# A change to a kernel

A Trainium2 kernel in raw Bass. Each change is traced through the code before it is run; then its result is given, and at the end why.

## The inputs

From the reference program:

~~~python
kernel_name = 'mk_gnn_preln_d2_gnn_r8_570a43'
~~~

The reference program's inputs, by name, type and shape:

~~~text
x: float32 [6250, 160]
src: int32 [100000]
dst: int32 [100000]
edge_attr_16: float32 [100000, 16]
edge_attr_4: float32 [100000, 4]
node_vec1: float32 [6250, 1]
L0_gnn_wm000: float32 [64, 1, 64]
L0_gnn_wm011: float32 [64, 1, 32]
L0_gnn_wm101: float32 [32, 1, 32]
L0_gnn_wm110: float32 [32, 1, 64]
L0_gnn_lm0: float32 [64, 64]
L0_gnn_lm1: float32 [32, 32]
L0_gnn_wu000: float32 [64, 64, 64]
L0_gnn_wu011: float32 [64, 32, 32]
L0_gnn_wu101: float32 [32, 64, 32]
L0_gnn_wu110: float32 [32, 32, 64]
L0_gnn_lu0: float32 [64, 64]
L0_gnn_lu1: float32 [32, 32]
L1_gnn_W_ss: float32 [64, 64]
L1_gnn_W_sv: float32 [64, 32]
L1_gnn_W_vs: float32 [32, 32]
L1_gnn_W_vv: float32 [32, 64]
L1_gnn_W_rad: float32 [160, 16]
L1_gnn_b_rad: float32 [160]
L1_gnn_L_s: float32 [64, 64]
L1_gnn_L_v: float32 [32, 32]
~~~

## The kernel

This version passes the check below. Parts that the changes do not touch are left out, as marked.

~~~python
from contextlib import ExitStack
import concourse.bass as bass
from concourse import mybir
import numpy as np
P = 128
N, E = 6250, 100000
F, S, V = 160, 64, 32
NB = -(-N // P)
NBE = NB + NB % 2
NN = NB * P
EC = -(-E // P)
EN = EC * P
SW = 2 * P
SLOTS, RSLOTS = 4, 8
W = (EN + NB * (SW - 1)) // SW
W = -(-W // RSLOTS) * RSLOTS
TURNS = W // RSLOTS
Q = -(-W // P)
R0, R1 = 8, 32
CH = 17
PIECES = EC // CH
assert PIECES * CH == EC and PIECES % 2 == 0
A0 = F + F + 3 * S + 3 * V
HALF = A0 // 2
TM = V + 3 * V
TW = TM + F
KC = -(-A0 // P)
WB = 0
WT = KC * F
WU = WT + 2 * TM
WF = WU + F
WG = WF + 2 * F
WZ = WG + F
W110 = WZ + S
WS = W110 + 8 * S
C_ID, C_TRI, C_ONE, C_IOTA, C_WIN = 0, P, 2 * P, 3 * P, 4 * P
CW = 4 * P + Q
EPS = 1e-5
def program(nc, xin, rec0, rec1, key0, key1, wsmall, wscale, wbig, const, out):
    f32, i32 = mybir.dt.float32, mybir.dt.int32
    ALU, ACT, AX = mybir.AluOpType, mybir.ActivationFunctionType, mybir.AxisListType
    ds = bass.ds
    ctx = ExitStack()
    with ctx:
        ctx.enter_context(nc.allow_non_contiguous_dma(reason="short tables"))
        def sb(name, shape, dt=f32):
            return ctx.enter_context(nc.sbuf_tensor(name, shape, dt))
        def sem(name):
            return ctx.enter_context(nc.semaphore(name))
        hD = nc.dram_tensor("h_rows", [NN, F], f32).ap()
        tD = nc.dram_tensor("t_rows", [NN, TW], f32).ap()
        x2D = nc.dram_tensor("x2_rows", [NN, F], f32).ap()
        posD = [nc.dram_tensor(f"pos{l}", [P, EC], i32).ap() for l in range(2)]
        eD = [nc.dram_tensor(f"sorted{l}", [EN + SW, r], i32).ap() for l, r in ((0, R0), (1, R1))]
        tabD = [nc.dram_tensor(f"windows{l}", [2, Q * P], i32).ap() for l in range(2)]
        baseD = [nc.dram_tensor(f"bases{l}", [1, Q * P], f32).ap() for l in range(2)]
        acc = sb("acc", [P, NB * A0])
        acc1 = acc[:, 0:NB * F]
        hS = sb("hS", [P, NB, F])
        RW = 9600
        room = sb("room", [P, RW])
        ws = sb("ws", [P, WS])
# ... lines 63 to 70 left out
        ps = ctx.enter_context(nc.psum_tensor("ps", [P, 8, 512], f32))
        ident, tri, ones, iota = (cst[:, c:c + P] for c in (C_ID, C_TRI, C_ONE, C_IOTA))
        at = [0]
        def early(words):
            at[0] += words
            return acc[:, at[0] - words:at[0]]
# ... lines 77 to 102 left out
        sent = [[sem(f"sent{l}{h}") for h in range(2)] for l in range(2)]
        tab_in = sem("tab_in")
        pool_go = sem("pool_go")
        rec_in = [[sem(f"rec_in{l}{s}") for s in range(RSLOTS)] for l in range(2)]
        row_in = [[sem(f"row_in{l}{s}") for s in range(SLOTS)] for l in range(2)]
        key_done = [sem(f"key_done{l}") for l in range(2)]
        scaled = [sem(f"scaled{l}") for l in range(2)]
        built = [sem(f"built{l}") for l in range(2)]
        summed = [sem(f"summed{l}") for l in range(2)]
        added = [sem(f"added{l}") for l in range(2)]
        attr_t, attr_c, gate_mm, gate_done = sem("attr_t"), sem("attr_c"), sem("gate_mm"), sem("gate_done")
        z_in, z_sum, v_add, z_t, z_t_sb, z_mm = sem("z_in"), sem("z_sum"), sem("v_add"), sem("z_t"), sem("z_t_sb"), sem("z_mm")
        msg = sem("msg")
        wbig_in, u_x_in = sem("wbig_in"), sem("u_x_in")
        agg_c, agg_t, agg_t_sb, agg_mm, agg_sb = sem("agg_c"), sem("agg_t"), sem("agg_t_sb"), sem("agg_mm"), sem("agg_sb")
        h_t, h_t_sb, z1_mm, z1_used = sem("h_t"), sem("h_t_sb"), sem("z1_mm"), sem("z1_used")
        u_norm, u_fin, g_made = sem("u_norm"), sem("u_fin"), sem("g_made")
        w000_scaled = sem("w000_scaled")
        z0_prod, z0_t, z0_t_sb, z0_mm = sem("z0_prod"), sem("z0_t"), sem("z0_t_sb"), sem("z0_mm")
        g_done, g_t, g_t_sb = sem("g_done"), sem("g_t"), sem("g_t_sb")
        y_done, u_var, u_std, h2_done = sem("y_done"), sem("u_var"), sem("u_std"), sem("h2_done")
        h2_kept, h2_t, h2_t_sb, t_mm, t_sb = sem("h2_kept"), sem("h2_t"), sem("h2_t_sb"), sem("t_mm"), sem("t_sb")
        u_dve = sem("u_dve")
        u_t_out, u_x2_out = sem("u_t_out"), sem("u_x2_out")
        f_x_in, f_pe, f_act, f_dve, f_out = sem("f_x_in"), sem("f_pe"), sem("f_act"), sem("f_dve"), sem("f_out")
        xu = room[:, 0:SLOTS * 2 * A0].rearrange("p (s c f) -> p s c f", s=SLOTS, c=2)
        oh = room[:, SLOTS * 2 * A0:SLOTS * 2 * (A0 + P)].rearrange("p (s c f) -> p s c f", s=SLOTS, c=2)
        at[0] = 0
        def part(words):
            at[0] += words
            assert at[0] <= RW
            return room[:, at[0] - words:at[0]]
        tb = part(SLOTS * 2 * TW).rearrange("p (s c f) -> p s c f", s=SLOTS, c=2)
        oh1 = part(4 * 2 * P).rearrange("p (s c f) -> p s c f", s=4, c=2)
        sc = part(2 * 2 * 192).rearrange("p (s c f) -> p s c f", s=2, c=2)
        mg = part(4 * 2 * F).rearrange("p (s c f) -> p s c f", s=4, c=2)
        gt = part(4 * 2 * F).rearrange("p (s c f) -> p s c f", s=4, c=2)
        zq, vq = (part(2 * 3 * V).rearrange("p (c v d) -> p c v d", c=2, d=3) for _ in range(2))
        atr = part(2 * P).rearrange("p (s f) -> p s f", s=2)
        zT = part(2 * 2 * P).rearrange("p (s f) -> p s f", s=2)
        at[0] = 0
        w000 = part(S * S // 2)
        w1x1 = part(V * V)
        mb = part(3 * 512)
        pz = part(3 * 512)
        gT = part(1024)
        aT = part(KC * P)
        ab = aT[:, 0:A0]
        cat = part(P)
        aS = [part(F) for _ in range(2)]
        catT = [part(P) for _ in range(2)]
        x1T = [part(P) for _ in range(2)]
        xb, y = part(F), part(F)
        cT = [acc[:, A0:A0 + 512], part(512)]
        o1, o1s = acc[:, 0:12 * V], acc[:, 12 * V:15 * V]
        st6, mv, jk = (acc[:, 17 * V + o:17 * V + o + k] for o, k in ((0, 6), (8, 4), (12, 1)))
        rwf = rw1.rearrange("p s r -> p (s r)").bitcast(f32)
        hT, hb = rwf[:, 0:2 * P], rwf[:, 2 * P:2 * P + F]
        x1b = rw0.rearrange("p s c r -> p (s c r)").bitcast(f32)[:, 0:3 * V]
        tS = base[:, 0:TW]
        fh, fT, fo, fx = (room[:, k * 512:k * 512 + n] for k, n in ((0, F), (1, 2 * P), (2, F), (3, F)))
        def loop(eng, n0, n1):
            return eng.Fori(n0, n1)
        def window_turns(eng, one):
            for s in range(RSLOTS):
                one(0, s)
            with loop(eng, 1, TURNS - 1) as it:
                for s in range(RSLOTS):
                    one(it, s)
            for s in range(RSLOTS):
                one(TURNS - 1, s)
        def at_least(eng, sem, value):
            if not isinstance(value, int) or value > 0:
                eng.wait_ge(sem, value)
        def pairs(eng, node):
            node(0, 0, first=True)
            node(1, 1)
            with loop(eng, 1, (NB - 1) // 2) as i:
                node(i * 2, 0)
                node(i * 2 + 1, 1)
            for b in range((NB - 1) // 2 * 2, NB):
                node(b, b % 2)
        block = ctx.enter_context(nc.Block())
        def send(sp, l):
            r, rec = ((R0, rec0), (R1, rec1))[l]
            sp.wait_ge(pos_stored, 16 * (l + 1))
            def one(j, h, first):
                k = j * 2 + h
                if not first:
                    sp.wait_ge(pos_stored, 16 * (l + 1))
                    sp.wait_ge(sent[l][h], j * (16 * CH))
                sp.dma_start(spos[:, h, :], posD[l][:, ds(k * CH, CH)]).then_inc(piece[l][h], 16)
                sp.dma_start(srec[:, h, 0:CH * r], rec[:, ds(k * (CH * r), CH * r)]).then_inc(piece[l][h], 16)
            for h in range(2):
                one(0, h, True)
            with loop(sp, 1, PIECES // 2) as j:
                for h in range(2):
                    one(j, h, False)
        def load_tables(sp, l):
            sp.wait_ge(tabs_stored, 48 * (l + 1))
            if l == 1:
                sp.wait_ge(added[0], W)
            sp.dma_start(tab[0:1, 0:W], tabD[l][0:1, 0:W]).then_inc(tab_in, 16)
            sp.dma_start(tab[0:1, W:2 * W], tabD[l][1:2, 0:W]).then_inc(tab_in, 16)
            sp.dma_start(base[:, :], baseD[l][0:1, 0:W].to_broadcast((P, W))).then_inc(tab_in, 16)
            sp.wait_ge(tab_in, 48 * (l + 1))
            sp.wait_ge(tail_stored, 32)
            for h in range(2):
                sp.wait_ge(sent[l][h], 16 * CH * (PIECES // 2))
        def windows(sp, l):
            r = (R0, R1)[l]
            def one(it, s):
                w = it * RSLOTS + s
                start = sp.value_load(tab[0:1, ds(w, 1)], min_val=0, max_val=EN)
                at_least(sp, (summed[0], msg)[l], (1, 2)[l] * (w - RSLOTS + 1))
                dst = rw0[:, s, :, :].rearrange("p c r -> p (c r)") if l == 0 else rw1[:, s, :]
                sp.dma_start(dst, eD[l][ds(start, SW), :].rearrange("(p c) r -> p (c r)", c=2)).then_inc(rec_in[l][s], 16)
            window_turns(sp, one)
        def nodes_io(sp):
            def rows(b):
                sp.wait_ge(t_sb, b + 1)
                sp.dma_start(tD[ds(b * P, P), :], tS).then_inc(u_t_out, 16)
            def one(b, first):
                if not first:
                    sp.wait_ge(y_done, b)
                sp.dma_start(xb, xin[ds(b * P, P), :]).then_inc(u_x_in, 16)
                if not first:
                    rows(b - 1)
                sp.wait_ge(y_done, b + 1)
                sp.dma_start(x2D[ds(b * P, P), :], y).then_inc(u_x2_out, 16)
            one(0, True)
            with loop(sp, 1, NB) as b:
                one(b, False)
            rows(NB - 1)
        @block.sync
        def _(sp):
            sp.dma_start(keys.bitcast(i32), key0).then_inc(in_key[0], 16)
            sp.dma_start(cst[:, :], const).then_inc(in_c, 16)
            sp.dma_start(xs, xin.rearrange("(b p) f -> p b f", p=P)).then_inc(in_x, 16)
            sp.dma_start(ws[:, :], wsmall).then_inc(in_ws, 16)
            sp.dma_start(scl, wscale).then_inc(in_ws, 16)
            sp.wait_ge(tail_ready, 3)
            for l, r in ((0, R0), (1, R1)):
                sp.dma_start(eD[l][EN:EN + SW, :].rearrange("(p c) r -> p (c r)", c=2),
                             tail[:, 0:2 * r]).then_inc(tail_stored, 16)
            for l in range(2):
                sp.wait_ge(pos_ready, l + 1)
                sp.dma_start(posD[l], posi.bitcast(i32)).then_inc(pos_stored, 16)
                sp.wait_ge(tabs_ready, l + 1)
                sp.dma_start(tabD[l][0, :].rearrange("(q p) -> p q", p=P), wsti).then_inc(tabs_stored, 16)
                sp.dma_start(tabD[l][1, :].rearrange("(q p) -> p q", p=P), wbi).then_inc(tabs_stored, 16)
                sp.dma_start(baseD[l][0, :].rearrange("(q p) -> p q", p=P), wbase).then_inc(tabs_stored, 16)
                if l == 0:
                    sp.dma_start(keys.bitcast(i32), key1).then_inc(in_key[1], 16)
                    sp.wait_ge(h_ready, 1)
                    sp.dma_start(hD.rearrange("(b p) f -> p b f", p=P), hS[:, :, :]).then_inc(h_stored, 16)
                    send(sp, 0)
            load_tables(sp, 0)
            windows(sp, 0)
            sp.wait_ge(summed[0], W)
            sp.dma_start(room[:, 0:S * S // 2 + V * V], wbig).then_inc(wbig_in, 16)
            nodes_io(sp)
            sp.wait_ge(u_t_out, 16 * NB)
            load_tables(sp, 1)
            windows(sp, 1)
            sp.wait_ge(u_x2_out, 16 * NB)
            def block_in(b, first):
                if not first:
                    sp.wait_ge(f_dve, b * 2)
                sp.dma_start(fx, x2D[ds(b * P, P), :]).then_inc(f_x_in, 16)
                sp.wait_ge(f_dve, (b + 1) * 2)
                sp.dma_start(out[ds(b * P, P), :], fo).then_inc(f_out, 16)
            sp.wait_ge(added[1], W)
            block_in(0, True)
            with loop(sp, 1, NB) as b:
                block_in(b, False)
            sp.wait_ge(f_out, 16 * NB)
        @block.gpsimd
        def _(pool):
            def scatter(l, load):
                r = (R0, R1)[l]
                def one(j, h):
                    pool.wait_ge(piece[l][h], (j + 1) * 32)
                    pool.sem_inc(pool_go, 1)
                    for k in range(CH):
                        nc.gpsimd.indirect_dma_start(
                            out=eD[l], out_offset=bass.IndirectOffsetOnAxis(ap=spos[:, h, k:k + 1], axis=0),
                            in_=srec[:, h, k * r:(k + 1) * r], in_offset=None).then_inc(sent[l][h], 16)
                if load:
                    def fetch(j, h, first):
                        k = j * 2 + h
                        if not first:
                            pool.wait_ge(sent[l][h], j * (16 * CH))
                        pool.dma_start(spos[:, h, :], posD[l][:, ds(k * CH, CH)]).then_inc(piece[l][h], 16)
                        pool.dma_start(srec[:, h, 0:CH * r], rec1[:, ds(k * (CH * r), CH * r)]).then_inc(piece[l][h], 16)
                    pool.wait_ge(pos_stored, 32)
                    for h in range(2):
                        pool.wait_ge(sent[0][h], 16 * CH * (PIECES // 2))
                    fetch(0, 0, True)
                    fetch(0, 1, True)
                    one(0, 0)
                    with loop(pool, 1, PIECES // 2) as j:
                        fetch(j, 0, False)
                        one(j - 1, 1)
                        fetch(j, 1, False)
                        one(j, 0)
                    one(PIECES // 2 - 1, 1)
                    for h in range(2):
                        pool.wait_ge(sent[l][h], 16 * CH * (PIECES // 2))
                else:
                    with loop(pool, 0, PIECES // 2) as j:
                        for h in range(2):
                            one(j, h)
            def gather(l):
                table = (hD, tD)[l]
                def one(it, s):
                    w = it * RSLOTS + s
                    pool.wait_ge(rec_in[l][s], (it + 1) * 16)
                    at_least(pool, (summed[0], v_add)[l], w - SLOTS + 1)
                    pool.sem_inc(pool_go, 1)
                    for c in range(2):
                        if l == 0:
                            dst, idx = xu[:, s % SLOTS, c, 0:F], rw0[:, s, c, 0:1]
                        else:
                            dst, idx = tb[:, s % SLOTS, c, :], rw1[:, s, c * R1:c * R1 + 1]
                        nc.gpsimd.indirect_dma_start(
                            out=dst, out_offset=None, in_=table,
                            in_offset=bass.IndirectOffsetOnAxis(ap=idx, axis=0)).then_inc(row_in[l][s % SLOTS], 16)
                window_turns(pool, one)
            scatter(0, False)
            pool.wait_ge(h_stored, 16)
            gather(0)
            scatter(1, True)
            pool.wait_ge(u_t_out, 16 * NB)
            pool.wait_ge(u_x2_out, 16 * NB)
            gather(1)
        @block.vector
        def _(dve):
            v = nc.vector
            class Steps:
                def __init__(self, s, start=0):
                    self.s, self.n, self.start = s, 0, start
                def inc(self, ins):
                    self.n += 1
                    ins.then_inc(self.s, 1)
                def link(self, ins):
                    self.inc(ins)
                    dve.wait_ge(self.s, self.start + self.n)
# ... lines 351 to 355 left out
            def ranks(l):
# ... lines 357 to 363 left out
                with loop(dve, 0, NBE) as b:
                    dve.wait_ge(dv_cnt[l], b + 1)
                    v.tensor_scalar(eq[0], blkf, iota[:, ds(b, 1)], 0.0, ALU.is_equal, ALU.add,
                                    accum_out=cnt[:, ds(b, 1)]).then_inc(dv_cnt[l], 1)
                dve.wait_ge(dv_cnt[l], NBE + 1)
                c.inc(v.memset(junk[:, 0:1], 0.0))
# ... lines 370 to 376 left out
                c.link(v.tensor_scalar(off, off, -1.0, None, ALU.add))
                v.tensor_scalar(eq[0], blkf, iota[:, 0:1], None, ALU.is_equal).then_inc(dv_rank[l], 1)
                with loop(dve, 0, NBE // 2) as j:
                    for h in range(2):
# ... lines 381 to 385 left out
                        dve.wait_ge(dv_rank[l], n + 1)
                        v.tensor_scalar(eq[1 - h], blkf, iota[:, ds(b + 1, 1)], None, ALU.is_equal).then_inc(dv_rank[l], 1)
                        v.copy_predicated(rank, eq[h].bitcast(i32), run[h]).then_inc(dv_rank[l], 1)
                dve.wait_ge(dv_rank[l], 3 * NBE + 1)
# ... lines 390 to 414 left out
            with loop(dve, 0, NB) as b:
                v.bn_stats(stats[:, ds(b, 1), :].rearrange("p b s -> p (b s)"),
                           xs[:, ds(b, 1), :].rearrange("p b s -> p (b s)")).then_inc(dv_bn, 1)
            dve.wait_ge(dv_bn, NB)
            me, mo, ve, vo = (stats[:, :, k:k + 1].rearrange("p b s -> p (b s)") for k in (1, 4, 2, 5))
# ... lines 420 to 428 left out
            def over(a):
                return a.rearrange("p (b o) -> p b o", o=1).to_broadcast((P, NB, F))
            c.link(v.tensor_tensor(hS[:, :, :], xs, over(mean), ALU.subtract))
            c.link(v.tensor_tensor(hS[:, :, :], hS[:, :, :], over(rstd), ALU.mult))
            v.tensor_scalar(hS[:, :, :], hS[:, :, :], 0.0, None, ALU.max).then_inc(h_ready, 1)
            ranks(1)
            dve.wait_ge(pos_stored, 32)
# ... lines 436 to 440 left out
            def rows_in(it, s):
                return (it * 2 + s // SLOTS + 1) * 32
            def one_hot(dst, s):
                return v.tensor_tensor(dst, iota.rearrange("p (o f) -> p o f", o=1).to_broadcast((P, 2, P)),
                                       keyf[:, s, :].rearrange("p (c o) -> p c o", o=1).to_broadcast((P, 2, P)), ALU.is_equal)
            def products(it, s):
                w, s4 = it * RSLOTS + s, s % SLOTS
                dve.wait_ge(row_in[0][s4], rows_in(it, s))
                dve.wait_ge(key_done[0], w + 1)
                one_hot(oh[:, s4, :, :], s).then_inc(built[0], 1)
                rr = rw0[:, s, :, 2:5].bitcast(f32)
                x0r = xu[:, s4, :, 2 * F:2 * F + 3 * S].rearrange("p c (k u) -> p c k u", k=3)
                v.tensor_tensor(x0r, xu[:, s4, :, 0:S].rearrange("p c (o u) -> p c o u", o=1).to_broadcast((P, 2, 3, S)),
                                rr.rearrange("p c (k o) -> p c k o", o=1).to_broadcast((P, 2, 3, S)), ALU.mult).then_inc(built[0], 1)
                x1r = xu[:, s4, :, 2 * F + 3 * S:A0].rearrange("p c (u k) -> p c u k", k=3)
                v.tensor_tensor(x1r, xu[:, s4, :, S:F].rearrange("p c (u k) -> p c u k", k=3),
                                rr.rearrange("p c (o k) -> p c o k", o=1).to_broadcast((P, 2, V, 3)), ALU.mult).then_inc(built[0], 1)
            def add(l, w, s):
                blk = dve.value_load(tab[0:1, ds(w + W, 1)], min_val=0, max_val=NB - 1)
                dve.wait_ge(summed[l], w + 1)
                at_least(dve, added[l], w)
                if l == 0:
                    a = acc[:, ds(blk * A0, A0)].rearrange("p (j f) -> p j f", j=2)
                    t = ps[:, 2 * (s % 2):2 * (s % 2) + 2, 0:HALF]
                else:
                    a, t = acc1[:, ds(blk * F, F)], ps[:, s % 2, 0:F]
                v.tensor_tensor(a, a, t, ALU.add).then_inc(added[l], 1)
            def edges0(it, s):
                products(it, s)
                if not (isinstance(it, int) and it == 0 and s == 0):
                    add(0, it * RSLOTS + s - 1, s - 1)
# ... lines 472 to 474 left out
            dve.wait_ge(wbig_in, 16)
            v.tensor_scalar(w000, w000, 5120.0 ** -0.5, None, ALU.mult).then_inc(w000_scaled, 1)
            U_DVE, U_FIN = 5, 7
            def finish(b, k, first=False):
                po = ps[:, 7, 0:F]
                if k == 0:
                    dve.wait_ge(u_x_in, (b + 1) * 16)
                    v.tensor_tensor(xb, xb, hS[:, ds(b, 1), :].rearrange("p b f -> p (b f)"), ALU.add).then_inc(u_fin, 1)
                elif k == 1:
                    dve.wait_ge(z0_mm, b * 8 + 8)
# ... lines 485 to 504 left out
                elif k == 5:
                    dve.wait_ge(u_fin, b * U_FIN + 7)
                    v.tensor_scalar(mv[:, 2:3], mv[:, 1:2], EPS, None, ALU.add).then_inc(u_var, 1)
            def normalised(b, k):
                if k == 0:
                    dve.wait_ge(u_std, b + 1)
                    v.reciprocal(mv[:, 3:4], mv[:, 2:3]).then_inc(u_norm, 1)
                elif k == 1:
                    dve.wait_ge(u_norm, b * 2 + 1)
                    v.tensor_scalar(hb, y, mv[:, 0:1], mv[:, 3:4], ALU.subtract, ALU.mult).then_inc(u_norm, 1)
                else:
                    dve.wait_ge(u_norm, b * 2 + 2)
                    v.tensor_scalar(hb, hb, 0.0, None, ALU.max).then_inc(h2_done, 1)
            def node(b, p, first=False):
                n = Steps(u_dve, b * U_DVE)
                def after(step):
                    dve.wait_ge(u_dve, n.start + step)
                x1 = hS[:, ds(b, 1), S:F].rearrange("p b (u k) -> p (b u) k", k=3)
                a1 = aS[p][:, S:F].rearrange("p (u k) -> p u k", k=3)
                def z0_product(j):
                    if j < 3:
                        dve.wait_ge(g_t, b * 2 + 2)
                    else:
                        dve.wait_ge(z0_t, b * 8 + j - 2)
                    v.tensor_tensor(pz[:, 512 * (j % 3):512 * (j % 3) + 512].rearrange("p (u v) -> p u v", v=S),
                                    hS[:, ds(b, 1), 8 * j:8 * j + 8].rearrange("p b (u o) -> p (b u) o", o=1).to_broadcast((P, 8, S)),
                                    aS[p][:, 0:S].rearrange("p (o v) -> p o v", o=1).to_broadcast((P, 8, S)),
                                    ALU.mult).then_inc(z0_prod, 1)
                def g_product(half):
                    if half:
                        dve.wait_ge(g_t, b * 2 + 1)
                    elif not first:
                        dve.wait_ge(z0_t, b * 8)
                    v.tensor_tensor(pz.rearrange("p (k u v) -> p k u v", k=3, v=V),
                                    x1[:, 16 * half:16 * half + 16, :].rearrange("p (u o) k -> p k u o", o=1).to_broadcast((P, 3, 16, V)),
                                    a1.rearrange("p (o v) k -> p k o v", o=1).to_broadcast((P, 3, 16, V)),
                                    ALU.mult).then_inc(g_made, 1)
                def g_sum(half):
                    dve.wait_ge(g_made, b * 2 + half + 1)
                    v.tensor_tensor(pz[:, 0:512], pz[:, 0:512], pz[:, 512:1024], ALU.add).then_inc(g_done, 1)
                def out1(u):
                    dve.wait_ge(z1_mm, b * 4 + u + 1)
                    if u:
                        after(u)
                    lo = 16 * (u // 2)
                    cf = (a1, x1)[u % 2][:, lo:lo + 16, :].rearrange("p (u o) k -> p k u o", o=1)
                    v.tensor_tensor(mb.rearrange("p (k j w) -> p k j w", k=3, w=V),
                                    ps[:, u % 2, :].rearrange("p (o j w) -> p o j w", o=1, w=V).to_broadcast((P, 3, 16, V)),
                                    cf.to_broadcast((P, 3, 16, V)), ALU.mult).then_inc(z1_used, 1)
                def out1_sum(u):
                    dve.wait_ge(z1_used, b * 4 + u + 1)
                    n.inc(v.tensor_reduce(o1[:, u * 3 * V:(u + 1) * 3 * V].rearrange("p (k w) -> p k w", k=3),
                                          mb.rearrange("p (k j w) -> p k w j", k=3, w=V), AX.X, ALU.add))
                def behind(part, k):
                    if not first:
                        part(b - 1, k)
# ... lines 561 to 602 left out
            dve.wait_ge(h2_kept, NB)
            c.link(v.memset(acc1, 0.0))
            def factors(it, s):
                w, s4, t2 = it * RSLOTS + s, s % SLOTS, s % 2
                ev = rw1[:, s, :].rearrange("p (c r) -> p c r", c=2)[:, :, 3:6].bitcast(f32)
                ev = ev.rearrange("p c (o d) -> p c o d", o=1).to_broadcast((P, 2, V, 3))
                dve.wait_ge(row_in[1][s4], rows_in(it, s))
                at_least(dve, z_sum, w)
                v.tensor_tensor(zq, tb[:, s4, :, TM + S:TW].rearrange("p c (v d) -> p c v d", d=3), ev, ALU.mult).then_inc(z_in, 1)
                at_least(dve, v_add, w)
                v.tensor_tensor(vq, tb[:, s4, :, 0:V].rearrange("p c (v o) -> p c v o", o=1).to_broadcast((P, 2, V, 3)),
                                ev, ALU.mult).then_inc(z_in, 1)
                dve.wait_ge(z_in, w * 2 + 1)
                at_least(dve, z_t, w - 1)
                v.tensor_reduce(sc[:, t2, :, 160:192], zq, AX.X, ALU.add).then_inc(z_sum, 1)
                dve.wait_ge(key_done[1], w + 1)
                at_least(dve, summed[1], w - 3)
                one_hot(oh1[:, s4, :, :], s).then_inc(built[1], 1)
                dve.wait_ge(z_in, w * 2 + 2)
                dve.wait_ge(scaled[1], (w + 1) * 2)
                v.tensor_tensor(mg[:, s4, :, S:F], vq.rearrange("p c v d -> p c (v d)"), sc[:, t2, :, 0:3 * V],
                                ALU.add).then_inc(v_add, 1)
            def gated(w, s):
                s4, t2 = s % SLOTS, s % 2
                dve.wait_ge(gate_done, w + 1)
                dve.wait_ge(z_mm, w + 1)
                v.tensor_tensor(mg[:, s4, :, 0:S], ps[:, 6 + t2, 0:2 * S].rearrange("p (c u) -> p c u", c=2),
                                gt[:, s4, :, 0:S], ALU.mult).then_inc(msg, 1)
                dve.wait_ge(v_add, w + 1)
                v.tensor_tensor(mg[:, s4, :, S:F], mg[:, s4, :, S:F], gt[:, s4, :, S:F], ALU.mult).then_inc(msg, 1)
            def edges1(it, s):
                w = it * RSLOTS + s
                start = isinstance(it, int) and it == 0
                factors(it, s)
                if not (start and s < 1):
                    gated(w - 1, s - 1)
                if not (start and s < 2):
                    add(1, w - 2, s - 2)
            window_turns(dve, edges1)
            gated(W - 1, W - 1)
            add(1, W - 2, W - 2)
            add(1, W - 1, W - 1)
            dve.wait_ge(added[1], W)
            def last(b, first):
                n = Steps(f_dve, b * 2)
                if not first:
                    dve.wait_ge(f_pe, (b - 1) * 2 + 1)
                a = acc1[:, ds(b * F, F)]
                h = hS[:, ds(b, 1), :].rearrange("p b f -> p (b f)")
                n.inc(v.tensor_tensor(fh, a, h, ALU.add))
                dve.wait_ge(f_x_in, (b + 1) * 16)
                dve.wait_ge(f_pe, b * 2 + 2)
                if not first:
                    dve.wait_ge(f_out, b * 16)
                n.inc(v.tensor_tensor(fo, ps[:, 7, 0:F], fx, ALU.add))
            last(0, True)
            with loop(dve, 1, NB) as b:
                last(b, False)
        @block.scalar
        def _(act):
            a = nc.scalar
            act.wait_ge(var_ready, 1)
            a.activation(tmpn, var, ACT.Sqrt).then_inc(std_ready, 1)
            def key(l, w, s, rec, turn):
                act.wait_ge(rec_in[l][s], (turn + 1) * 16)
                at_least(act, built[l], (3, 1)[l] * (w - RSLOTS + 1))
                a.activation(keyf[:, s, :], rec, ACT.Identity, bias=base[:, ds(w, 1)]).then_inc(key_done[l], 1)
            def dist(it, s):
                s4 = s % SLOTS
                key(0, it * RSLOTS + s, s, rw0[:, s, :, 1:2].rearrange("p c o -> p (c o)"), it)
                act.wait_ge(row_in[0][s4], (it * 2 + s // SLOTS + 1) * 32)
                for cc in range(2):
                    a.activation(xu[:, s4, cc, F:2 * F], xu[:, s4, cc, 0:F], ACT.Copy,
                                 scale=rw0[:, s, cc, 5:6].bitcast(f32)).then_inc(scaled[0], 1)
            act.wait_ge(tab_in, 48)
            window_turns(act, dist)
            def copy_sums(b, first=False):
                h = hS[:, ds(b, 1), :].rearrange("p b f -> p (b f)")
                if not first:
                    act.wait_ge(agg_mm, b)
                    act.wait_ge(h_t, b)
                a.activation(ab, acc[:, ds(b * A0, A0)], ACT.Copy).then_inc(agg_c, 1)
                a.activation(x1b, h[:, S:F], ACT.Copy)
                a.activation(cat[:, S:2 * S], h[:, 0:S], ACT.Copy)
                act.wait_ge(agg_t, b + 1)
                a.activation(aT[:, 0:4 * P], ps[:, 5, :], ACT.Copy)
                a.activation(aT[0:A0 - 4 * P, 4 * P:5 * P], ps[0:A0 - 4 * P, 6, 0:P], ACT.Copy).then_inc(agg_t_sb, 1)
            def copy_aggregates(b, p, first=False):
                act.wait_ge(agg_mm, b + 1)
                a.activation(cat[:, 0:S], ps[:, 5, 0:S], ACT.Copy)
                if not first:
                    act.wait_ge(z1_used, b * 4 - 4)
                    act.wait_ge(z0_mm, b * 8 - 8)
                a.activation(aS[p], ps[:, 5, 0:F], ACT.Copy).then_inc(agg_sb, 1)
            def copy_factors(b, p):
                act.wait_ge(h_t, b + 1)
                a.activation(catT[p], ps[:, 6, 0:P], ACT.Copy)
                a.activation(x1T[p][0:3 * V, :], ps[0:3 * V, 6, P:2 * P], ACT.Copy).then_inc(h_t_sb, 1)
            def std(b):
                act.wait_ge(u_var, b + 1)
                a.activation(mv[:, 2:3], mv[:, 2:3], ACT.Sqrt).then_inc(u_std, 1)
            def copy_h2(b):
                act.wait_ge(h2_t, b + 1)
                a.activation(hT[:, 0:P], ps[:, 5, 0:P], ACT.Copy)
                a.activation(hT[0:V, P:2 * P], ps[0:V, 5, P:2 * P], ACT.Copy).then_inc(h2_t_sb, 1)
                a.activation(hS[:, ds(b, 1), :].rearrange("p b f -> p (b f)"), hb, ACT.Copy).then_inc(h2_kept, 1)
            def copy_rows(b, first=False):
                act.wait_ge(t_mm, b + 1)
                if not first:
                    act.wait_ge(u_t_out, b * 16)
                a.activation(tS[:, TM:TW], hb, ACT.Copy)
                a.activation(tS[:, 0:TM], ps[:, 6, 0:TM], ACT.Copy).then_inc(t_sb, 1)
            def node(b, p, first=False):
                last = isinstance(b, int) and b == NB - 1
                def g_copy(half):
                    act.wait_ge(g_t, b * 2 + half + 1)
                    if not first:
                        act.wait_ge(z0_mm, b * 8)
                    a.activation(gT[:, half * 512:half * 512 + 512], ps[:, 4, :], ACT.Copy).then_inc(g_t_sb, 1)
                def z0_copy(j):
                    act.wait_ge(z0_t, b * 8 + j + 1)
                    if not (first and j < 2):
                        act.wait_ge(z0_mm, b * 8 + j - 1)
                    a.activation(cT[j % 2], ps[:, 2 + j % 2, :], ACT.Copy).then_inc(z0_t_sb, 1)
                if not last:
                    copy_sums(b + 1)
# ... lines 729 to 744 left out
            act.wait_ge(added[0], W)
            copy_sums(0, True)
            copy_aggregates(0, 0, True)
            copy_factors(0, 0)
            pairs(act, node)
            std(NB - 1)
            copy_h2(NB - 1)
            copy_rows(NB - 1)
            def key1(turn, w, s):
                key(1, w, s, rw1[:, s, :].rearrange("p (c r) -> p c r", c=2)[:, :, 1:2].rearrange("p c o -> p (c o)"), turn)
            def attributes(w, s):
                act.wait_ge(attr_t, w + 1)
                at_least(act, gate_mm, w - 1)
                a.activation(atr[0:2 * R1, s % 2, :], ps[0:2 * R1, 4, 0:P], ACT.Copy).then_inc(attr_c, 1)
            def gates(w, s):
                act.wait_ge(gate_mm, w + 1)
                at_least(act, msg, 2 * (w - 3))
                a.activation(gt[:, s % SLOTS, :, :], ps[:, 2:4, 0:F], ACT.Sigmoid).then_inc(gate_done, 1)
            def edges1(it, s):
                w, s4, t2 = it * RSLOTS + s, s % SLOTS, s % 2
                nxt = not (isinstance(it, int) and w == W - 1)
                act.wait_ge(row_in[1][s4], (it * 2 + s // SLOTS + 1) * 32)
                at_least(act, z_t, w - 1)
                at_least(act, v_add, w - 1)
                for cc in range(2):
                    a.activation(sc[:, t2, cc, 0:160], tb[:, s4, cc, V:V + 160], ACT.Copy,
                                 scale=rw1[:, s, cc * R1 + 2:cc * R1 + 3].bitcast(f32)).then_inc(scaled[1], 1)
                if nxt:
                    key1(it + (s + 1) // RSLOTS, w + 1, (s + 1) % RSLOTS)
                    attributes(w + 1, s + 1)
                act.wait_ge(z_t, w + 1)
                at_least(act, z_mm, w - 1)
                a.activation(zT[0:S + V, t2, :], ps[0:S + V, 5, 0:2 * P], ACT.Copy).then_inc(z_t_sb, 1)
                if nxt:
                    gates(w + 1, s + 1)
            act.wait_ge(tab_in, 96)
            key1(0, 0, 0)
            attributes(0, 0)
            gates(0, 0)
            window_turns(act, edges1)
            with loop(act, 0, NB) as b:
                act.wait_ge(f_pe, b * 2 + 1)
                a.activation(fT[:, 0:P], ps[:, 5, 0:P], ACT.Copy)
                a.activation(fT[0:V, P:2 * P], ps[0:V, 5, P:2 * P], ACT.Copy).then_inc(f_act, 1)
        @block.tensor
        def _(pe):
            t = nc.tensor
            def flip(dst, src):
                return t.matmul(dst, src, ident, start=True, stop=True)
            def turn(dst, src):
                return t.transpose(dst, src, ident)
            pe.wait_ge(in_c, 16)
            for l in range(2):
                pe.wait_ge(cnt_ready, l + 1)
                t.matmul(ps[:, 0, 0:NBE], tri, cnt, start=True, stop=True)
                t.matmul(ps[:, 0, 64:64 + NBE], ones, cnt, start=True, stop=True).then_inc(off_ready, 1)
            def sums(it, s):
                w, s4 = it * RSLOTS + s, s % SLOTS
                pe.wait_ge(built[0], (w + 1) * 3)
                pe.wait_ge(scaled[0], (w + 1) * 2)
                at_least(pe, added[0], w - 1)
                for cc in range(2):
                    for j in range(2):
                        last = t.matmul(ps[:, 2 * (s % 2) + j, 0:HALF], oh[:, s4, cc, :],
                                        xu[:, s4, cc, j * HALF:(j + 1) * HALF], start=(cc == 0), stop=(cc == 1))
                last.then_inc(summed[0], 1)
            window_turns(pe, sums)
            pe.wait_ge(added[0], W)
            pe.wait_ge(wbig_in, 16)
            def sums_t(b):
                pe.wait_ge(agg_c, b + 1)
                for k in range(KC):
                    n = min(P, A0 - k * P)
                    last = turn(ps[0:n, 5 + k // 4, (k % 4) * P:(k % 4) * P + P], ab[:, k * P:k * P + n])
                last.then_inc(agg_t, 1)
            def aggregate(b):
                pe.wait_ge(agg_t_sb, b + 1)
                for k in range(KC):
                    n = min(P, A0 - k * P)
                    last = t.matmul(ps[:, 5, 0:F], aT[0:n, k * P:(k + 1) * P], ws[0:n, WB + k * F:WB + (k + 1) * F],
                                    start=(k == 0), stop=(k == KC - 1))
                last.then_inc(agg_mm, 1)
            def factors_t(b):
                pe.wait_ge(agg_sb, b + 1)
                turn(ps[:, 6, 0:P], cat)
                turn(ps[0:3 * V, 6, P:2 * P], x1b).then_inc(h_t, 1)
            def h2_flips(b):
                pe.wait_ge(h2_done, b + 1)
                turn(ps[:, 5, 0:P], hb[:, 0:P])
                turn(ps[0:V, 5, P:2 * P], hb[:, P:F]).then_inc(h2_t, 1)
            def rows(b):
                pe.wait_ge(h2_t_sb, b + 1)
                t.matmul(ps[:, 6, 0:TM], hT[:, 0:P], ws[:, WT:WT + TM], start=True, stop=False)
                t.matmul(ps[:, 6, 0:TM], hT[0:V, P:2 * P], ws[0:V, WT + TM:WT + 2 * TM], start=False, stop=True).then_inc(t_mm, 1)
            def z1(b, p, u, first=False):
                if not first:
                    pe.wait_ge(z1_used, b * 4 + u - 1)
                lo = (S, 0)[u % 2]
                t.matmul(ps[:, u % 2, :], catT[p][lo:lo + S, :], w1x1[lo:lo + S, (u // 2) * 512:(u // 2) * 512 + 512],
                         start=True, stop=True).then_inc(z1_mm, 1)
            def node(b, p, first=False):
                last_block = isinstance(b, int) and b == NB - 1
                def g_turned(half):
                    pe.wait_ge(g_done, b * 2 + half + 1)
                    if half or not first:
                        pe.wait_ge(g_t_sb, b * 2 + half)
                    for c in range(4):
                        for k in (0, 2):
                            last = t.matmul(ps[:, 4, c * P:c * P + P], pz[:, k * 512 + c * P:k * 512 + c * P + P], ident,
                                            start=(k == 0), stop=(k == 2))
                    last.then_inc(g_t, 1)
                def z0_turned(j):
                    pe.wait_ge(z0_prod, b * 8 + j + 1)
                    if not (first and j < 2):
                        pe.wait_ge(z0_t_sb, b * 8 + j - 1)
                    for c in range(4):
                        last = turn(ps[:, 2 + j % 2, c * P:c * P + P], pz[:, 512 * (j % 3) + c * P:512 * (j % 3) + c * P + P])
                    last.then_inc(z0_t, 1)
                def z0_product(j):
                    pe.wait_ge(z0_t_sb, b * 8 + j + 1)
                    for c in range(4):
                        m = j * 4 + c
                        last = t.matmul(ps[:, 7, 0:S], cT[j % 2][:, c * P:c * P + P], w000[:, m * S:(m + 1) * S],
                                        start=False, stop=(m == 31))
                    last.then_inc(z0_mm, 1)
                if not last_block:
                    if not first and not (isinstance(b, int) and b == 1):
# ... lines 872 to 920 left out
            def attributes(it, w, s):
                pe.wait_ge(rec_in[1][s], (it + 1) * 16)
                at_least(pe, attr_c, w)
                flip(ps[0:2 * R1, 4, 0:P], rw1[:, s, :].bitcast(f32)).then_inc(attr_t, 1)
            def gate(w, s):
                pe.wait_ge(attr_c, w + 1)
                at_least(pe, gate_done, w)
                for cc in range(2):
                    k = slice(cc * R1, (cc + 1) * R1)
                    last = t.matmul(ps[:, 2 + cc, 0:F], atr[k, s % 2, :], ws[k, WG:WG + F], start=True, stop=True)
                last.then_inc(gate_mm, 1)
            def sums1(w, s):
                pe.wait_ge(msg, 2 * (w + 1))
                pe.wait_ge(built[1], w + 1)
                at_least(pe, added[1], w - 1)
                for cc in range(2):
                    last = t.matmul(ps[:, s % 2, 0:F], oh1[:, s % SLOTS, cc, :], mg[:, s % SLOTS, cc, :],
                                    start=(cc == 0), stop=(cc == 1))
                last.then_inc(summed[1], 1)
            def edges1(it, s):
                w, t2 = it * RSLOTS + s, s % 2
                nxt = not (isinstance(it, int) and w == W - 1)
                if nxt:
                    attributes(it + (s + 1) // RSLOTS, w + 1, (s + 1) % RSLOTS)
                pe.wait_ge(scaled[1], (w + 1) * 2)
                pe.wait_ge(z_sum, w + 1)
                at_least(pe, z_t_sb, w)
                for cc in range(2):
                    last = flip(ps[0:S + V, 5, cc * P:(cc + 1) * P], sc[:, t2, cc, 96:192])
                last.then_inc(z_t, 1)
                if nxt:
                    gate(w + 1, s + 1)
                pe.wait_ge(z_t_sb, w + 1)
                at_least(pe, msg, 2 * (w - 1))
                for cc in range(2):
                    last = t.matmul(ps[:, 6 + t2, cc * S:(cc + 1) * S], zT[0:S + V, t2, cc * P:(cc + 1) * P],
                                    ws[0:S + V, WZ:WZ + S], start=True, stop=True)
                last.then_inc(z_mm, 1)
                if not (isinstance(it, int) and w == 0):
                    sums1(w - 1, s - 1)
            pe.wait_ge(t_sb, NB)
            attributes(0, 0, 0)
            gate(0, 0)
            window_turns(pe, edges1)
            sums1(W - 1, W - 1)
            def last_block(b, first):
                pe.wait_ge(f_dve, b * 2 + 1)
                if not first:
                    pe.wait_ge(f_act, b)
                flip(ps[:, 5, 0:P], fh[:, 0:P])
                flip(ps[0:V, 5, P:2 * P], fh[:, P:F]).then_inc(f_pe, 1)
                pe.wait_ge(f_act, b + 1)
                t.matmul(ps[:, 7, 0:F], fT[:, 0:P], ws[:, WF:WF + F], start=True, stop=False)
                t.matmul(ps[:, 7, 0:F], fT[0:V, P:2 * P], ws[0:V, WF + F:WF + 2 * F], start=False, stop=True).then_inc(f_pe, 1)
            pe.wait_ge(gate_done, W)
            last_block(0, True)
            with loop(pe, 1, NB) as b:
                last_block(b, False)
_ORDER = ["x", "rec0", "rec1", "key0", "key1", "wsmall", "wscale", "wbig", "const"]
def constants():
    c = np.zeros((P, CW), np.float32)
    c[:, C_ID:C_ID + P] = np.eye(P)
    c[:, C_TRI:C_TRI + P] = np.triu(np.ones((P, P)), 1)
    c[:, C_ONE:C_ONE + P] = 1.0
    c[:, C_IOTA:C_IOTA + P] = np.arange(P)
    c[:, C_WIN:C_WIN + Q] = np.arange(Q * P).reshape(Q, P).T
    return c
def place(ws, w000, w011, w101, w110, lm0, lm1, m000, m011, m101, m110, lu0, lu1, ss, sv, vs, vv, rad, bias, ls, lv):
    full = np.zeros((KC * P, F), np.float32)
    full[0:S, 0:S] = lm0
    full[F:F + S, 0:S] = m000
    for k in range(3):
        full[S + k:F:3, S + k::3] = lm1
        full[F + S + k:2 * F:3, S + k::3] = m101
        full[2 * F + k * S:2 * F + (k + 1) * S, S + k::3] = m011
        full[2 * F + 3 * S + k:A0:3, 0:S] = m110
    for k in range(KC):
        ws[:, WB + k * F:WB + (k + 1) * F] = full[k * P:(k + 1) * P]
    def two(at, m, n):
        ws[:, at:at + n] = m[0:P]
        ws[0:V, at + n:at + 2 * n] = m[P:F]
    t = np.zeros((F, TM), np.float32)
    t[0:S, 0:V] = sv
    for k in range(3):
        t[S + k::3, V + k::3] = vs
    two(WT, t, TM)
    ws[0:S, WZ:WZ + S], ws[S:S + V, WZ:WZ + S] = ss, vv
    u = np.zeros((F, F), np.float32)
    u[0:S, 0:S] = lu0
    f = np.zeros((F, F), np.float32)
    f[0:S, 0:S] = ls
    for k in range(3):
        u[S + k::3, S + k::3] = lu1
        f[S + k::3, S + k::3] = lv
    ws[S:P, WU:WU + S] = u[0:S, 0:S]
    ws[0:3 * V, WU + S:WU + F] = u[S:F, S:F]
    two(WF, f, F)
    for c in range(2):
        ws[c * R1 + 6:c * R1 + 22, WG:WG + F] = rad.T
        ws[c * R1 + 22, WG:WG + F] = bias
    for c in range(8):
        ws[:, W110 + c * S:W110 + (c + 1) * S] = w110[c * P:(c + 1) * P]
def kernel(**inputs):
# ... lines 1024 to 1061 left out
    args = [nc.dram_tensor(f"in_{n}", arrays[n].shape, _mybir.dt.from_np(arrays[n].dtype), kind="ExternalInput").ap()
            for n in _ORDER]
    o = nc.dram_tensor("out_0", (NN, F), _mybir.dt.float32, kind="ExternalOutput").ap()
# ... lines 1065 to 1068 left out
~~~

## The check

Each version is built for the chip and then run in the instruction-level simulator with its race detector on. The run must end, and the outputs must be finite and agree with the reference within bounds. A version can fail by a data race, a semaphore race, a deadlock, NaN or inf, wrong values, a read of memory that it has not written, or a refusal by the build. The simulator fills memory that was never written with NaN and refuses most reads of bytes that still belong to an earlier tile.

## Change 1, to the kernel above

~~~diff
--- before.py
+++ after.py
@@ -124,7 +124,9 @@
         h2_kept, h2_t, h2_t_sb, t_mm, t_sb = sem("h2_kept"), sem("h2_t"), sem("h2_t_sb"), sem("t_mm"), sem("t_sb")
         u_dve = sem("u_dve")
         u_t_out, u_x2_out = sem("u_t_out"), sem("u_x2_out")
-        f_x_in, f_pe, f_act, f_dve, f_out = sem("f_x_in"), sem("f_pe"), sem("f_act"), sem("f_dve"), sem("f_out")
+        f_x_in = [sem(f"f_x_in{p}") for p in range(2)]
+        f_add, f_t, f_t_sb, f_mm = sem("f_add"), sem("f_t"), sem("f_t_sb"), sem("f_mm")
+        f_done, f_out = sem("f_done"), [sem(f"f_out{p}") for p in range(2)]
         xu = room[:, 0:SLOTS * 2 * A0].rearrange("p (s c f) -> p s c f", s=SLOTS, c=2)
         oh = room[:, SLOTS * 2 * A0:SLOTS * 2 * (A0 + P)].rearrange("p (s c f) -> p s c f", s=SLOTS, c=2)
         at[0] = 0
@@ -160,9 +162,22 @@
         hT, hb = rwf[:, 0:2 * P], rwf[:, 2 * P:2 * P + F]
         x1b = rw0.rearrange("p s c r -> p (s c r)").bitcast(f32)[:, 0:3 * V]
         tS = base[:, 0:TW]
-        fh, fT, fo, fx = (room[:, k * 512:k * 512 + n] for k, n in ((0, F), (1, 2 * P), (2, F), (3, F)))
+        fh, fT, fo, fx = ([room[:, (2 * k + p) * 256:(2 * k + p) * 256 + n] for p in range(2)]
+                          for k, n in ((0, F), (1, 2 * P), (2, F), (3, F)))
         def loop(eng, n0, n1):
             return eng.Fori(n0, n1)
+        def output_pairs(eng, ahead, behind):
+            ahead(0, 0, 0)
+            ahead(1, 1, 0)
+            behind(0, 0, 0)
+            with loop(eng, 1, (NB - 1) // 2) as i:
+                ahead(i * 2, 0, i)
+                behind(i * 2 - 1, 1, i - 1)
+                ahead(i * 2 + 1, 1, i)
+                behind(i * 2, 0, i)
+            ahead(NB - 1, 0, NB // 2)
+            behind(NB - 2, 1, NB // 2 - 1)
+            behind(NB - 1, 0, NB // 2)
         def window_turns(eng, one):
             for s in range(RSLOTS):
                 one(0, s)
@@ -266,17 +281,16 @@
             load_tables(sp, 1)
             windows(sp, 1)
             sp.wait_ge(u_x2_out, 16 * NB)
-            def block_in(b, first):
-                if not first:
-                    sp.wait_ge(f_dve, b * 2)
-                sp.dma_start(fx, x2D[ds(b * P, P), :]).then_inc(f_x_in, 16)
-                sp.wait_ge(f_dve, (b + 1) * 2)
-                sp.dma_start(out[ds(b * P, P), :], fo).then_inc(f_out, 16)
+            def load(b, p, i):
+                at_least(sp, f_done, b - 1)
+                sp.dma_start(fx[p], x2D[ds(b * P, P), :]).then_inc(f_x_in[p], 16)
+            def store(b, p, i):
+                sp.wait_ge(f_done, b + 1)
+                sp.dma_start(out[ds(b * P, P), :], fo[p]).then_inc(f_out[p], 16)
             sp.wait_ge(added[1], W)
-            block_in(0, True)
-            with loop(sp, 1, NB) as b:
-                block_in(b, False)
-            sp.wait_ge(f_out, 16 * NB)
+            output_pairs(sp, load, store)
+            sp.wait_ge(f_out[0], 16 * (NB - NB // 2))
+            sp.wait_ge(f_out[1], 16 * (NB // 2))
         @block.gpsimd
         def _(pool):
             def scatter(l, load):
@@ -643,21 +657,16 @@
             add(1, W - 2, W - 2)
             add(1, W - 1, W - 1)
             dve.wait_ge(added[1], W)
-            def last(b, first):
-                n = Steps(f_dve, b * 2)
-                if not first:
-                    dve.wait_ge(f_pe, (b - 1) * 2 + 1)
-                a = acc1[:, ds(b * F, F)]
-                h = hS[:, ds(b, 1), :].rearrange("p b f -> p (b f)")
-                n.inc(v.tensor_tensor(fh, a, h, ALU.add))
-                dve.wait_ge(f_x_in, (b + 1) * 16)
-                dve.wait_ge(f_pe, b * 2 + 2)
-                if not first:
-                    dve.wait_ge(f_out, b * 16)
-                n.inc(v.tensor_tensor(fo, ps[:, 7, 0:F], fx, ALU.add))
-            last(0, True)
-            with loop(dve, 1, NB) as b:
-                last(b, False)
+            def total(b, p, i):
+                dve.wait_ge(f_mm, b + 1)
+                dve.wait_ge(f_x_in[p], i * 16 + 16)
+                at_least(dve, f_out[p], i * 16)
+                v.tensor_tensor(fo[p], ps[:, 6 + p, 0:F], fx[p], ALU.add).then_inc(f_done, 1)
+            def sum_h(b, p, i):
+                at_least(dve, f_t, b - 1)
+                v.tensor_tensor(fh[p], acc1[:, ds(b * F, F)], hS[:, ds(b, 1), :].rearrange("p b f -> p (b f)"),
+                                ALU.add).then_inc(f_add, 1)
+            output_pairs(dve, sum_h, total)
         @block.scalar
         def _(act):
             a = nc.scalar
@@ -782,10 +791,12 @@
             attributes(0, 0)
             gates(0, 0)
             window_turns(act, edges1)
-            with loop(act, 0, NB) as b:
-                act.wait_ge(f_pe, b * 2 + 1)
-                a.activation(fT[:, 0:P], ps[:, 5, 0:P], ACT.Copy)
-                a.activation(fT[0:V, P:2 * P], ps[0:V, 5, P:2 * P], ACT.Copy).then_inc(f_act, 1)
+            def sum_t(b, p, i):
+                act.wait_ge(f_t, b + 1)
+                at_least(act, f_mm, b - 1)
+                a.activation(fT[p][:, 0:P], ps[:, 4 + p, 0:P], ACT.Copy)
+                a.activation(fT[p][0:V, P:2 * P], ps[0:V, 4 + p, P:2 * P], ACT.Copy).then_inc(f_t_sb, 1)
+            output_pairs(act, sum_t, lambda b, p, i: None)
         @block.tensor
         def _(pe):
             t = nc.tensor
@@ -963,19 +974,18 @@
             gate(0, 0)
             window_turns(pe, edges1)
             sums1(W - 1, W - 1)
-            def last_block(b, first):
-                pe.wait_ge(f_dve, b * 2 + 1)
-                if not first:
-                    pe.wait_ge(f_act, b)
-                flip(ps[:, 5, 0:P], fh[:, 0:P])
-                flip(ps[0:V, 5, P:2 * P], fh[:, P:F]).then_inc(f_pe, 1)
-                pe.wait_ge(f_act, b + 1)
-                t.matmul(ps[:, 7, 0:F], fT[:, 0:P], ws[:, WF:WF + F], start=True, stop=False)
-                t.matmul(ps[:, 7, 0:F], fT[0:V, P:2 * P], ws[0:V, WF + F:WF + 2 * F], start=False, stop=True).then_inc(f_pe, 1)
+            def product(b, p, i):
+                pe.wait_ge(f_t_sb, b + 1)
+                at_least(pe, f_done, b - 1)
+                t.matmul(ps[:, 6 + p, 0:F], fT[p][:, 0:P], ws[:, WF:WF + F], start=True, stop=False)
+                t.matmul(ps[:, 6 + p, 0:F], fT[p][0:V, P:2 * P], ws[0:V, WF + F:WF + 2 * F], start=False, stop=True).then_inc(f_mm, 1)
+            def sum_t(b, p, i):
+                pe.wait_ge(f_add, b + 1)
+                at_least(pe, f_t_sb, b - 1)
+                flip(ps[:, 4 + p, 0:P], fh[p][:, 0:P])
+                flip(ps[0:V, 4 + p, P:2 * P], fh[p][:, P:F]).then_inc(f_t, 1)
             pe.wait_ge(gate_done, W)
-            last_block(0, True)
-            with loop(pe, 1, NB) as b:
-                last_block(b, False)
+            output_pairs(pe, sum_t, product)
 _ORDER = ["x", "rec0", "rec1", "key0", "key1", "wsmall", "wscale", "wbig", "const"]
 def constants():
     c = np.zeros((P, CW), np.float32)
~~~

### Trace

1. The hunks in diff order.
 - Semaphores: `f_x_in, f_pe, f_act, f_dve, f_out` go. In come `f_x_in[2]`, `f_add`, `f_t`, `f_t_sb`, `f_mm`, `f_done` and `f_out[2]`.
 - Buffers: `fh, fT, fo, fx` become pairs at `room` word `(2*k + p)*256`. `output_pairs` is new.
 - SP: `load` and `store` replace `block_in`, and there are two final waits.
 - DVE: `sum_h` and `total` replace `last`. The sum is read from bank `6 + p`.
 - ACT: `sum_t` copies bank `4 + p` into `fT[p]`.
 - PE: `sum_t` writes bank `4 + p`, and `product` writes bank `6 + p`.

2. Coverage by `output_pairs`. NB = ceil(6250/128) = 49, and `(NB - 1)//2` = 24, so the loop runs i = 1..23.
 - The prologue is ahead 0, ahead 1, behind 0.
 - i=1: ahead 2, behind 1, ahead 3, behind 2.
 - i=12: ahead 24, behind 23, ahead 25, behind 24.
 - i=23: ahead 46, behind 45, ahead 47, behind 46.
 - The tail is ahead 48, behind 47, behind 48, with i arguments 24, 23, 24.
 Every block 0..48 appears once in each role, with p = b % 2 and i = b // 2. The tail relies on odd NB, and 49 is odd.

3. Do the buffers overlap? In words: `fh` 0..160 and 256..416; `fT` 512..768 and 768..1024; `fo` 1024..1184 and 1280..1440; `fx` 1536..1696 and 1792..1952. They are disjoint and within RW = 9600. No SBUF is added.

4. What did those words hold before? `tb` takes 4*2*288 = 2304 words from 0, so all eight buffers lie in it.
 - `load(0)` and now also `load(1)` are issued after `sp.wait_ge(added[1], W)`.
 - The last readers of `tb` are ACT's `sc` copies and DVE's `zq` and `vq` products.
 - DVE waits `scaled[1]` to (w+1)*2 and `z_in` to w*2+2 before its `mg` add. That add precedes `msg`, then `summed[1]`, then `added[1]`.
 - The gathers into `tb` are waited through `row_in` before any of these reads.
 So `added[1]` at W is after every access, `fx[1]` in slot 3 (1728..2304) included. DVE's `fh` and `fo` writes follow its own `added[1]` wait, and ACT's `fT` writes follow through `f_add` and `f_t`.

5. PSUM banks on entry.
 - Bank 4: ACT's last `attributes` read is ordered by `pe.wait_ge(gate_done, W)`, since gates follow attributes on ACT, and the gate matmul itself waits `attr_c`.
 - Bank 5: PE waits `z_t_sb` to W before the last z matmul.
 - Banks 6 and 7: DVE's reads in `gated` raise `msg`, and `sums1` waits 2*(w+1), so 2W has been met on PE before the output phase. These banks are therefore free before `product(0)` and `product(1)`.
 - Banks 0 and 1 are not touched by the new phase.

6. PSUM reuse inside the phase.
 - PE `sum_t(b)` writes bank 4+p after `f_t_sb` >= b-1. For b=2 that is 1, raised by ACT's copy of block 0. For b=48 it is 47, block 46's copy. That is exactly the last user of the bank.
 - `product(b)` waits `f_done` >= b-1, so `total(b-2)` has read bank 6+p.
 - Can PE write a bank while ACT or DVE reads it? The other reader, of block b-1, is on the other parity's bank. The Trainium skill's PSUM page makes the bank × quadrant the unit of collision, and different banks run clean. The new waits keep each bank exclusive.
 - `product` is two adjacent matmuls in one bank, start then stop, with no other `start=True` to that bank between them.
 - The second flip's `start=True` clears only bits in its bank. The first flip's data stays, and nothing accumulates there.

7. SBUF reuse.
 - `fh[p]`: `sum_h(b)` waits `f_t` >= b-1, so the flips of b-2 have read it. `f_t` sits on the second flip, and matmuls complete in program order by the TensorE page.
 - `fT[p]`: ACT waits `f_mm` >= b-1, so both matmuls of b-2 are finished.
 - `f_t_sb` sits on the second of two ACT copies. ScalarE is a strict FIFO by the same page, and the two copies write separate columns. Does the unincremented copy remain open? The increment follows a later instruction of that in-order engine, so the first copy is behind it.
 - `fx[p]`: `load(b)` waits `f_done` >= b-1, meaning `total(b-2)` has read it.
 - `fo[p]`: `total(b)` waits `f_out[p]` >= i*16. For b=2 that is 16, block 0's store. For b=48 it is 384, twenty-four stores of even blocks 0..46.

8. Could two DMAs in flight share a semaphore, the fault the DMA page warns of?
 - `load(b)` needs `total(b-2)`, which waited `f_x_in[p]` to the full count of load b-2, (i-1)*16+16. Only one load per parity is in flight.
 - `store(b)` needs `f_done` >= b+1, and `total(b)` waited for store b-2. Only one store per parity is in flight.
 - Loads 0 and 1 are in flight together, but on different semaphores. This closes by the parity split.

9. The zero wait: `behind(i*2 - 1, 1, i - 1)` at i=1 makes `at_least(dve, f_out[1], 0)` with a register value, so a wait is emitted. It is met at once. Nothing raises `f_out[1]` before `total(1)`, and block 1 needs no protection. It closes.

10. Deadlock? First trips:
 - DVE does h0, h1 (`f_add` 2), then waits `f_mm` 1.
 - PE does t0, t1 (`f_t` 2), then product 0 at `f_t_sb` 1.
 - ACT copies 0 and 1, then waits `f_t` 3.
 - PE reaches `f_mm` 1, then t2 waits `f_add` 3.
 - DVE total 0 raises `f_done` 1, then h2 (`f_t` >= 1) raises `f_add` 3.
 - PE t2, then product 1; DVE total 1.
 - SP: store 0 at `f_done` 1, load 2 at 1, store 1 at 2, load 3 at 2.
 Steady state at i=12:
 - DVE h24 needs `f_t` 23.
 - PE t24 needs `f_add` 25 and `f_t_sb` 23.
 - product 23 needs `f_t_sb` 24 and `f_done` 22.
 - total 23 needs `f_x_in[1]` 192.
 Total 23 waits for load 23. SP issues load 23 before store 22 and needs only `f_done` 22, raised by total 21.
 Tail: h48 needs `f_t` 47, load 48 needs `f_done` 47, store 47 needs 48, total 48 needs `f_mm` 49 and `f_x_in[0]` 400. No wait looks forward.

11. Final waits: `16*(49-24)` = 400 for even stores (25 blocks) and 384 for odd (24). Both match.

12. Operands and leftovers.
 - The DVE sum takes one PSUM and one SBUF input. `sum_h` takes two SBUF inputs, both starting at partition 0.
 - Matmul outputs are 160 or 128 columns, within a bank.
 - x2D was fully stored through `u_x2_out`. `ws` at WF and `hS` are as before.
 - No use of `f_pe`, `f_act` or `f_dve` is printed any more. The finish/node lines left out belong to the earlier node phase and are not guessed at.
 - Semaphores grow by four. The printed ones stay near a hundred, against the 256 on the core, of which some are reserved.

13. Weighing: no fault was found. The riskiest new access is `load(b)` into `fx[p]` ahead of `total(b-1)`, closed by `at_least(sp, f_done, b - 1)`. Next is PE's early flip into bank 4+p, closed by `at_least(pe, f_t_sb, b - 1)`. The forecast is that the version passes. What risk remains lies in how the builder treats the new index expressions.

Verdict before the run: it passes the check (chance of passing: 91 in 100).

### Result

The version passed the check.

## Why change 1 passed

A near version failed with a semaphore race:

~~~text
SemaphoreRace: DVE (I-4607) waits for semaphore $213 f_x_in >= 16, which can be met by SP (I-1031) (incremented it to 16) and also by SP (I-1032) (incremented it to 32): on hardware the wait may pass after either.
~~~

From that version to this one (the hunks that bear on the fault; 2 others are left out):

~~~diff
--- before.py
+++ after.py
@@ -125,6 +125,7 @@
         u_dve = sem("u_dve")
         u_t_out, u_x2_out = sem("u_t_out"), sem("u_x2_out")
-        f_x_in, f_add, f_t, f_t_sb, f_mm = sem("f_x_in"), sem("f_add"), sem("f_t"), sem("f_t_sb"), sem("f_mm")
-        f_done, f_out = sem("f_done"), sem("f_out")
+        f_x_in = [sem(f"f_x_in{p}") for p in range(2)]
+        f_add, f_t, f_t_sb, f_mm = sem("f_add"), sem("f_t"), sem("f_t_sb"), sem("f_mm")
+        f_done, f_out = sem("f_done"), [sem(f"f_out{p}") for p in range(2)]
         xu = room[:, 0:SLOTS * 2 * A0].rearrange("p (s c f) -> p s c f", s=SLOTS, c=2)
         oh = room[:, SLOTS * 2 * A0:SLOTS * 2 * (A0 + P)].rearrange("p (s c f) -> p s c f", s=SLOTS, c=2)
@@ -166,4 +167,16 @@
         def loop(eng, n0, n1):
             return eng.Fori(n0, n1)
+        def output_pairs(eng, ahead, behind):
+            ahead(0, 0, 0)
+            ahead(1, 1, 0)
+            behind(0, 0, 0)
+            with loop(eng, 1, (NB - 1) // 2) as i:
+                ahead(i * 2, 0, i)
+                behind(i * 2 - 1, 1, i - 1)
+                ahead(i * 2 + 1, 1, i)
+                behind(i * 2, 0, i)
+            ahead(NB - 1, 0, NB // 2)
+            behind(NB - 2, 1, NB // 2 - 1)
+            behind(NB - 1, 0, NB // 2)
         def window_turns(eng, one):
             for s in range(RSLOTS):
@@ -269,16 +282,14 @@
             windows(sp, 1)
             sp.wait_ge(u_x2_out, 16 * NB)
-            def store(b, p):
+            def load(b, p, i):
+                at_least(sp, f_done, b - 1)
+                sp.dma_start(fx[p], x2D[ds(b * P, P), :]).then_inc(f_x_in[p], 16)
+            def store(b, p, i):
                 sp.wait_ge(f_done, b + 1)
-                sp.dma_start(out[ds(b * P, P), :], fo[p]).then_inc(f_out, 16)
-            def load_store(b, p, first=False):
-                at_least(sp, f_done, b - 1)
-                sp.dma_start(fx[p], x2D[ds(b * P, P), :]).then_inc(f_x_in, 16)
-                if not first:
-                    store(b - 1, 1 - p)
+                sp.dma_start(out[ds(b * P, P), :], fo[p]).then_inc(f_out[p], 16)
             sp.wait_ge(added[1], W)
-            pairs(sp, load_store)
-            store(NB - 1, (NB - 1) % 2)
-            sp.wait_ge(f_out, 16 * NB)
+            output_pairs(sp, load, store)
+            sp.wait_ge(f_out[0], 16 * (NB - NB // 2))
+            sp.wait_ge(f_out[1], 16 * (NB // 2))
         @block.gpsimd
         def _(pool):
@@ -647,17 +658,14 @@
             add(1, W - 1, W - 1)
             dve.wait_ge(added[1], W)
-            def total(b, p):
+            def total(b, p, i):
                 dve.wait_ge(f_mm, b + 1)
-                dve.wait_ge(f_x_in, (b + 1) * 16)
-                at_least(dve, f_out, (b - 1) * 16)
+                dve.wait_ge(f_x_in[p], i * 16 + 16)
+                at_least(dve, f_out[p], i * 16)
                 v.tensor_tensor(fo[p], ps[:, 6 + p, 0:F], fx[p], ALU.add).then_inc(f_done, 1)
-            def last(b, p, first=False):
+            def sum_h(b, p, i):
                 at_least(dve, f_t, b - 1)
                 v.tensor_tensor(fh[p], acc1[:, ds(b * F, F)], hS[:, ds(b, 1), :].rearrange("p b f -> p (b f)"),
                                 ALU.add).then_inc(f_add, 1)
-                if not first:
-                    total(b - 1, 1 - p)
-            pairs(dve, last)
-            total(NB - 1, (NB - 1) % 2)
+            output_pairs(dve, sum_h, total)
         @block.scalar
         def _(act):
~~~

The place most easily broken is the early load. SP issues `load(0)` and `load(1)` with no `f_done` wait between them, because `b - 1` is -1 and 0. Both DMAs can be in flight while DVE waits for block 0.

The near version had the same double buffers and the same guard `at_least(sp, f_done, b - 1)`, but one `f_x_in`. Its first total waited `dve.wait_ge(f_x_in, (b + 1) * 16)`, that is 16. The message names two SP increments, to 16 and to 32, either of which may satisfy that wait. By the text they are likely loads 0 and 1.

The Trainium skill's DMA page gives the mechanism. The engines serving a DMA finish independently, so a second DMA's partial increments can fill the first one's count. It asks for one semaphore per in-flight slot.

Here `then_inc(f_x_in[p], 16)` and `dve.wait_ge(f_x_in[p], i * 16 + 16)` keep the counts apart. On one parity, `load(b)` waits until `total(b-2)` is done, and that total had already waited for the full count of load b-2.

`f_out[p]` does the same for stores. In the near version `at_least(dve, f_out, (b - 1) * 16)` could be met with help from store b-1. Its message does not name that wait; not run separately.

The trace in hindsight. The forecast was right. Step 8 decided it: it tested shared DMA semaphores, found loads 0 and 1 in flight together, and closed the question with the parity split. Step 13 ranks `at_least(sp, f_done, b - 1)` as the closing line; that line protects the buffer, yet it also stood in the failing near version, so the line that tells the two apart is the per-parity semaphore of step 8. The pass settles, for the simulator, the doubt about the builder and the index expressions, and the register-valued zero wait of step 9. It settles nothing about the chip. Step 12 set aside the left-out lines and did not rest on them.

To carry over. When a loop's DMAs are double-buffered so that two can be in flight and a wait counts only the first, check that each in-flight slot has its own semaphore and that the next DMA on it is issued only after its full count was waited for; a correct buffer-reuse wait does not supply this.
